# A change to a kernel

A Trainium2 kernel in raw Bass. Each change is traced through the code before it is run; then its result is given, and at the end why.

## The inputs

From the reference program:

~~~python
kernel_name = 'mk_decoder_postln_d1_seqx_r8_cb0b83'
~~~

The reference program's inputs, by name, type and shape:

~~~text
x: float32 [4, 256, 256]
ctx_1024: float32 [4, 256, 128]
L0_attn_Wq: float32 [2048, 256]
L0_attn_Wk: float32 [2048, 256]
L0_attn_Wv: float32 [2048, 256]
L0_attn_Wa: float32 [2048, 256]
L0_attn_ba: float32 [2048]
L0_attn_Wb: float32 [16, 256]
L0_attn_bb: float32 [16]
L0_attn_Wg: float32 [2048, 256]
L0_attn_Wo: float32 [256, 2048]
L0_attn_qc_w: float32 [2048, 1, 4]
L0_attn_qc_b: float32 [2048]
L0_attn_kc_w: float32 [2048, 1, 4]
L0_attn_kc_b: float32 [2048]
L0_attn_vc_w: float32 [2048, 1, 4]
L0_attn_vc_b: float32 [2048]
L0_attn_ln_g: float32 [128]
L0_attn_ln_b: float32 [128]
L0_xattn_in_proj_w: float32 [256, 128]
L0_xattn_conv_w: float32 [256, 1, 4]
L0_xattn_conv_b: float32 [256]
L0_xattn_x_proj_w: float32 [40, 256]
L0_xattn_dt_proj_w: float32 [256, 8]
L0_xattn_dt_proj_b: float32 [256]
L0_xattn_A_log: float32 [256, 16]
L0_xattn_D: float32 [256]
L0_ffn_w1: float32 [1024, 256]
L0_ffn_w2: float32 [1024, 256]
L0_ffn_w3: float32 [256, 1024]
~~~

## The kernel

This version passes the check below. Parts that the changes do not touch are left out, as marked.

~~~python
from contextlib import ExitStack
import numpy as np
import concourse.bass as bass
from concourse import mybir
ALU = mybir.AluOpType
ACT = mybir.ActivationFunctionType
F32 = mybir.dt.float32
BF16 = mybir.dt.bfloat16
AX = mybir.AxisListType.X
P = 128
B, S, HID = 4, 256, 256
T = B * S
H, D = 16, 128
SCALE = D ** -0.5
HG = 4
G = H // HG
NB = HG * B
KT = HID // P
TAPS = 4
EPS = 1e-5
N8 = S // 8
N = 16
BC = 2 * N
SPLIT = 6
NV = 3 * TAPS + 4
def flat(ap):
    return ap.rearrange("p s b -> p (s b)") if len(ap.shape) == 3 else ap.rearrange("p k s b -> p k (s b)")
def lowbit(n):
    return n & -n
RING = 6
def plan_attention():
    steps, grams, merges = [], [("block", 0)], []
    ahead, within = [], []
    for n in range(N8):
        mid = 8 * (n + 1)
        if mid < S:
            merges += [(mid, q) for q in range(lowbit(mid) // 8)]
    taken = done = 0
    for n in range(N8):
        mid = 8 * (n + 1)
        steps.append((mid - 4, 4, 0))
        if mid == S:
            break
        ng = lowbit(mid) // 8
        until = min(len(merges), done + RING)
        until = min(until, max(taken + 3, done + ng))
        ahead.append(list(range(taken, until)))
        taken = until
        grams += [("merge", j) for j in ahead[-1]] + [("block", n + 1)]
        within.append([])
        for q in range(ng):
            steps.append((mid, lowbit(mid), q))
            done += 1
            if taken < min(done + RING, len(merges)) and merges[taken][0] == mid:
                within[-1].append(taken)
                grams.append(("merge", taken))
                taken += 1
            else:
                within[-1].append(None)
    return steps, grams, merges, ahead, within
STEPS, GRAMS, MERGES, AHEAD, WITHIN = plan_attention()
STEP = {s: i for i, s in enumerate(STEPS)}
GRAM = {g: i for i, g in enumerate(GRAMS)}
MERGE = {a: j for j, a in enumerate(MERGES)}
def merge_step(j):
    mid, q = MERGES[j]
    return STEP[(mid, lowbit(mid), q)]
def gram_taker(g):
    return "vec" if g[0] == "block" else "act"
def taken_by(i):
    e = gram_taker(GRAMS[i])
    return e, sum(gram_taker(g) == e for g in GRAMS[:i + 1])
def masked_by_pool(j):
    return lowbit(MERGES[j][0]) <= 16
def pool_masks(j):
    return sum(masked_by_pool(i) for i in range(j + 1))
RESCALE = []
for _n in range(N8):
    if _n:
        RESCALE.append(8 * _n + 4)
    _mid = 8 * (_n + 1)
    if _mid < S and lowbit(_mid) != _mid:
        RESCALE.append(_mid)
Y_ORDER = [(half, b) for half in range(S // P) for b in range(B)]
RESCALED = {mid: i + 1 for i, mid in enumerate(RESCALE)}
def free(ap, offset, dims):
    return bass.AP(ap.tensor, ap.offset + offset, [ap.ap[0]] + dims)
def pairs(t, hl):
    return t[:, :, hl * B:hl * B + B].rearrange("p s b -> p b s")
def columns(block, m, q):
    return block.rearrange("p s b -> p (s b)")[:, q::m // 8]
def attention(nc, ctx, d, sb, sem, bank, c):
    xT = sb("xT", [P, KT, T])
    wall = sb("wall", [P, HG, 4, KT, D])
    wg = sb("wg", [P, HG, KT, D])
    wbT = sb("wbT", [P, KT, 3 * BC])
    vec = sb("vec", [P, HG, NV])
    bb = sb("bb", [P, 1])
    beta = sb("beta", [P, T], BF16)
    pick = sb("pick", [P, HG], BF16)
    wo = sb("wo", [P, HG, HID])
    lnv = sb("lnv", [P, 2])
    K = sb("K", [P, S, NB])
    KQ = sb("KQ", [P, 2, S, NB])
    W = sb("W", [P, S, NB])
    A = sb("A", [P, S, NB])
    RP = sb("RP", [P, 2, S, NB])
    V = sb("V", [P, NB * S + 64])
    V4 = sb("V4", [P, 8, NB])
    E = sb("E", [P, 2, 2, 4, 4 * NB])
    C5 = sb("C5", [P, 2, 2, 5 * NB])
    GH = sb("GH", [P, 2, 2, 4, 4, NB])
    pend = sb("pend", [P, 2, 2, 2, 4 * NB])
    tmp = sb("tmp", [P, 4, NB])
    prod = sb("prod", [P, 8, 4, NB])
    red = sb("red", [P, 2, 4 * NB])
    gm8 = sb("gm8", [P, 2, 2, 8 * NB])
    gmM = sb("gmM", [P, RING, 256])
    VT = sb("VT", [P, 2, P])
    tot = {m: sb(f"tot{m}", [P, S // m, NB]) for m in (4, 8, 16, 32, 64, 128)}
    tot[2] = RP[:, 0, 0:S // 2, :]
    yacc, cst = c.x1, c.cst
    Vr = V[:, 0:NB * S].rearrange("p (s b) -> p s b", b=NB)
    Kf, Of = (t.rearrange("p s b -> p (s b)") for t in (K[:, :, :], RP[:, 1]))
    RAW = B * (S + TAPS - 1)
    raw = [V[:, i * RAW:(i + 1) * RAW].rearrange("p (b s) -> p b s", b=B) for i in range(2)]
    sq = [RP[:, 0].rearrange("p s b -> p (s b)")[:, i * 512:(i + 1) * 512] for i in range(2)]
    sd = V
    b_rest = Kf[:, 0:T]
    b_part = Kf[:, T:T + T // 2].bitcast(BF16)
    BD, GM, TR, RR = bank[0:2], bank[2:4], bank[4:6], bank[6:8]
    PJ = [GM[0], GM[1], TR[0], TR[1]]
    bands = c.ps[:, 0:2 * 512].rearrange("p (x k u f) -> p x k u f", x=2, k=2, u=4)
    bandps = [t[:, :].rearrange("p (k u f) -> p k u f", k=2, u=4) for t in BD]
    s_in = sem("inputs_loaded")
    s_wts = sem("weights_loaded")
    s_late = sem("late_weights_loaded")
    s_arr = sem("engines_arrived")
    s_go = sem("next_group")
    names = ["proj_done", "proj_taken", "conv_done", "silu_done", "decay_ready", "beta_ready",
             "kq_ready", "w_ready", "pads_zero", "gram_done", "gram_vec", "gram_act", "gram_pool", "band_done",
             "gh_ready", "decays_ready", "v4_ready", "v_ready", "turn_done", "turned",
             "merge_done", "merged", "rescaled", "o_ready", "mean_done", "centred", "squared",
             "var_done", "ln_ready", "std_ready", "scaled", "affine_done", "norm_ready", "gate_done", "gate_ready", "y_done", "y_added",
             "dve_step", "pool_step", "affine_ready", "picked"]
    q = {n: sem(n) for n in names}
    s_x1 = sem("x1_step")
    s_x1s = sem("x1_std")
    s_const = sem("constants_set")
    s_bproj, s_braw, s_bsplit = sem("beta_projected"), sem("beta_raw"), sem("beta_split")
    c.s_x1, c.s_go = s_x1, s_go
    all_group_sems = [q[n] for n in names]
    NA = 2 * HG * 2
    def item_of(j):
        if j < NA:
            return j // 4, 3 + (j // 2) % 2, j % 2
        j -= NA
        return j // 6, 2 - (j // 2) % 3, j % 2
    NJ = 5 * HG * 2
    def sync_prog(sp):
        sp.dma_start(xT[:, :, :], d["xT"].rearrange("(k p) t -> p k t", p=P)).then_inc(s_in, 16)
        sp.dma_start(wbT[:, :, :], d["wbT"].rearrange("(k p) h -> p k h", p=P)).then_inc(s_in, 16)
        sp.dma_start(bb[0:3 * BC, :], d["bb"]).then_inc(s_in, 16)
        sp.dma_start(lnv[:, :], d["lnv"]).then_inc(s_in, 16)
        sp.dma_start(cst[:, :], d["cst"]).then_inc(s_in, 16)
        def load_projections(g):
            sp.dma_start(wall[:, :, :, :, :], d["wall"][g]).then_inc(s_wts, 16)
        def load_vectors(g):
            sp.dma_start(vec[:, :, :], d["vec"][g]).then_inc(s_wts, 16)
        def group(g, last):
            sp.dma_start(wg[:, :, :, :], d["wg"][g]).then_inc(s_late, 16)
            sp.dma_start(wo[:, :, :], d["wo"][g]).then_inc(s_late, 16)
            if not last:
                sp.wait_ge(q["proj_done"], NJ)
                load_projections(g + 1)
# ... lines 176 to 187 left out
        with sp.Fori(0, G - 1) as g:
            group(g, False)
        group(G - 1, True)
    def group_end(eng, g):
        eng.drain().then_inc(s_arr, 1)
        eng.wait_ge(s_go, g + 2)
    def pe_prog(pe):
# ... lines 195 to 198 left out
        for half in range(2):
            for kt in range(KT):
                mm = pe.matmul(BD[half][0:3 * BC, :], wbT[:, kt, :], xT[:, kt, 512 * half:512 * half + 512],
                               start=(kt == 0), stop=(kt == KT - 1))
            mm.then_inc(s_bproj, 1)
        pe.wait_ge(s_go, 1)
        with pe.Fori(0, G) as g:
            for j in range(NJ):
# ... lines 207 to 209 left out
                if mat < 4:
                    for kt in range(KT):
                        mm = pe.matmul(PJ[j % 4][:, :], wall[:, hl, mat, kt, :],
                                       xT[:, kt, 512 * half:512 * half + 512],
                                       start=(kt == 0), stop=(kt == KT - 1))
                else:
                    pe.wait_ge(s_bsplit, SPLIT)
                    pe.wait_ge(q["picked"], 1)
                    mm = pe.matmul(PJ[j % 4][:, :], pick[0:3 * BC, hl:hl + 1].broadcast_to([3 * BC, P]),
                                   beta[0:3 * BC, 512 * half:512 * half + 512], start=True, stop=True)
                mm.then_inc(q["proj_done"], 1)
            pe.wait_ge(q["proj_taken"], NJ)
            pe.wait_ge(q["kq_ready"], HG)
            pe.wait_ge(q["silu_done"], 3 * HG)
            def gram(i):
                kind, at = GRAMS[i]
                if i >= 2:
                    e, k = taken_by(i - 2)
                    pe.wait_ge(q["gram_" + e], k)
                mid, qi = (8 * at, 0) if kind == "block" else MERGES[at]
                m = 8 if kind == "block" else lowbit(mid)
                tau = mid if kind == "block" else mid - m
                kk = columns(K[:, tau:tau + m, :], m, qi)
                qq = KQ[:, :, mid:mid + m, qi::m // 8]
                out = GM[i % 2][:, 0:256].rearrange("p (k t b) -> p k t b", k=2, t=m)
                pe.matmul(out, kk, qq, start=True, stop=True).then_inc(q["gram_done"], 1)
            def band(n):
                pe.wait_ge(q["gram_vec"], n + 1)
                if n:
                    pe.wait_ge(q["gh_ready"], n)
                for x in range(2):
                    for u in range(4):
                        mm = pe.matmul(bandps[x][:, :, u, NB * u:],
                                       cst[:, SEL + 4 * x + u:SEL + 4 * x + u + 1].broadcast_to([P, P]),
                                       gm8[:, n % 2, :, NB * (4 * x + u):NB * (4 * x + 4)],
                                       start=(u == 0), stop=(u == 3), skip_group_check=True)
                mm.then_inc(q["band_done"], 1)
            def turn(s):
                mid, m, qi = STEPS[s]
                if m == 4:
                    pe.wait_ge(q["v4_ready"], mid // 8 + 1)
                    src = columns(V4[:, :, :], 8, 0)
                else:
                    if qi == 0:
                        pe.wait_ge(q["v_ready"], mid // 8)
                    src = columns(Vr[:, mid - m:mid, :], m, qi)
                if s >= 2:
                    pe.wait_ge(q["turned"], s - 1)
                pe.transpose(TR[s % 2][:, 0:P], src, ident).then_inc(q["turn_done"], 1)
            def merge(s):
                mid, m, qi = STEPS[s]
                pe.wait_ge(q["turned"], s + 1)
                if s >= 2:
                    pe.wait_ge(q["merged"], s - 1)
                if m == 4:
                    n = mid // 8
                    rhs = gm8[:, n % 2, :, 4 * NB:]
                    out = RR[s % 2][:, 0:8 * NB].rearrange("p (k f) -> p k f", k=2)
                else:
                    j = MERGE[(mid, qi)]
                    if masked_by_pool(j):
                        pe.wait_ge(q["gram_pool"], pool_masks(j))
                    else:
                        pe.wait_ge(q["gram_act"], j + 1)
                    rhs, out = gmM[:, j % RING, :], RR[s % 2][:, 0:256]
                pe.matmul(out, VT[:, s % 2, :], rhs, start=True, stop=True)\
                  .then_inc(q["merge_done"], 1)
            gram(0)
            band(0)
            for n in range(N8):
                if n + 1 < N8:
                    for j in AHEAD[n]:
                        gram(GRAM[("merge", j)])
                    gram(GRAM[("block", n + 1)])
                s = STEP[(8 * n + 4, 4, 0)]
                turn(s)
                merge(s)
                if n + 1 < N8:
                    band(n + 1)
                    mid = 8 * (n + 1)
                    ng = lowbit(mid) // 8
                    s0 = STEP[(mid, lowbit(mid), 0)]
                    turn(s0)
                    for i in range(ng):
                        if i + 1 < ng:
                            turn(s0 + i + 1)
                        merge(s0 + i)
                        if WITHIN[n][i] is not None:
                            gram(GRAM[("merge", WITHIN[n][i])])
            pe.wait_ge(s_late, 32)
            for j in range(2 * HG):
                if j >= 2:
                    pe.wait_ge(q["gate_ready"], j - 1)
                elif j == 0:
                    pe.wait_ge(q["turned"], len(STEPS))
                for kt in range(KT):
                    mm = pe.matmul(TR[j % 2][:, :], wg[:, j // 2, kt, :],
                                   xT[:, kt, 512 * (j % 2):512 * (j % 2) + 512],
                                   start=(kt == 0), stop=(kt == KT - 1))
                mm.then_inc(q["gate_done"], 1)
            pe.wait_ge(q["o_ready"], N8)
            def mean(i):
                if i >= 2:
                    pe.wait_ge(q["centred"], i - 1)
                pe.matmul(BD[i % 2][:, :], ones, Of[:, 512 * i:512 * i + 512],
                          start=True, stop=True).then_inc(q["mean_done"], 1)
            def var(i):
                pe.wait_ge(q["squared"], i + 1)
                if i >= 2:
                    pe.wait_ge(q["ln_ready"], i - 1)
                pe.matmul(GM[i % 2][:, :], ones, sq[i % 2],
                          start=True, stop=True).then_inc(q["var_done"], 1)
            mean(0)
            for i in range(8):
                if i < 7:
                    mean(i + 1)
                var(i)
            pe.wait_ge(q["merged"], len(STEPS))
            for i, (half, b_) in enumerate(Y_ORDER):
                pe.wait_ge(q["norm_ready"], 4 * half + 4)
                if i >= 2:
                    pe.wait_ge(q["y_added"], i - 1)
                for hl in range(HG):
                    mm = pe.matmul(RR[i % 2][:, 0:HID], RP[:, 1, P * half:P * half + P, hl * B + b_],
                                   wo[:, hl, :], start=(hl == 0), stop=(hl == HG - 1))
                mm.then_inc(q["y_done"], 1)
            group_end(pe, g)
    def act_prog(act):
        act.wait_ge(s_in, 16 * 5)
        act.wait_ge(s_const, 2)
        act.wait_ge(s_bproj, 2)
        b2 = c.ps[0:3 * BC, 0:2 * 512]
        act.activation(b_rest[0:3 * BC, :], b2, ACT.Sigmoid, bias=bb[0:3 * BC, :]).then_inc(s_braw, 1)
        act.activation(beta[0:3 * BC, :], b2, ACT.Sigmoid, bias=bb[0:3 * BC, :]).then_inc(s_braw, 1)
        act.wait_ge(s_go, 1)
        with act.Fori(0, G) as g:
            act.wait_ge(q["pads_zero"], 1)
            for j in range(NA):
                hl, mat, half = item_of(j)
                act.wait_ge(q["proj_done"], j + 1)
                dst = pairs(A[:, :, :] if mat == 3 else KQ[:, 0], hl)[:, 2 * half:2 * half + 2, :]
                ps = PJ[j % 4][:, :].rearrange("p (b s) -> p b s", b=2)
                if mat == 3:
                    act.activation(dst, ps, ACT.Sigmoid, bias=vec[:, hl, NV - 1:NV])\
                       .then_inc(q["proj_taken"], 1)
                else:
                    act.copy(dst, ps).then_inc(q["proj_taken"], 1)
            def silu(i):
                hl, mat = i // 3, 2 - i % 3
                act.wait_ge(q["conv_done"], i + 1)
                dst = conv_dst(hl, mat)
                act.activation(dst, dst, ACT.Silu, bias=vec[:, hl, 3 * TAPS + mat:3 * TAPS + mat + 1])\
                   .then_inc(q["silu_done"], 1)
            for j in range(NA, NJ):
                hl, mat, half = item_of(j)
                i = (j - NA) // 2
                act.wait_ge(q["proj_done"], j + 1)
                if i >= 2 and half == 0:
                    act.wait_ge(q["conv_done"], i - 1)
                ps = PJ[j % 4][:, :].rearrange("p (b s) -> p b s", b=2)
                act.copy(raw[i % 2][:, 2 * half:2 * half + 2, TAPS - 1:], ps)\
                   .then_inc(q["affine_ready"], 1)
                act.activation(conv_dst(hl, mat)[:, 2 * half:2 * half + 2, :], ps, ACT.Copy,
                               scale=vec[:, hl, TAPS * mat + 3:TAPS * mat + 4])\
                   .then_inc(q["proj_taken"], 1)
                if half == 1 and i >= 1:
                    silu(i - 1)
            silu(3 * HG - 1)
            def gram_out(j):
                m = lowbit(MERGES[j][0])
                nb = P // m
                i = GRAM[("merge", j)]
                act.wait_ge(q["gram_done"], i + 1)
                if j >= RING:
                    act.wait_ge(q["merge_done"], merge_step(j - RING) + 1)
                if masked_by_pool(j):
                    act.copy(gmM[:, j % RING, :], GM[i % 2][:, 0:256]).then_inc(q["gram_act"], 1)
                    return
                for b_ in range(nb):
                    src = GM[i % 2][:, 0:256].rearrange("p (f b) -> p f b", b=nb)[:, :, b_]
                    dst = gmM[:, j % RING, :].rearrange("p (f b) -> p f b", b=nb)[:, :, b_]
                    keep = SCALE if m == 128 else cst[:, KEEP[m] + b_:KEEP[m] + b_ + 1]
                    ins = act.activation(dst, src, ACT.Copy, scale=keep)
                ins.then_inc(q["gram_act"], 1)
            def grams_out(js):
                for j in js:
                    gram_out(j)
            def turn_out(s):
                act.wait_ge(q["turn_done"], s + 1)
                if s >= 2:
                    act.wait_ge(q["merge_done"], s - 1)
                act.copy(VT[:, s % 2, :], TR[s % 2][:, 0:P]).then_inc(q["turned"], 1)
            for n in range(N8):
# ... lines 403 to 420 left out
            for i in range(8 + 1):
                if i < 8:
                    act.wait_ge(q["centred"], i + 1)
                    if i >= 2:
                        act.wait_ge(q["var_done"], i - 1)
                    act.activation(sq[i % 2], Of[:, 512 * i:512 * i + 512], ACT.Square)\
                       .then_inc(q["squared"], 1)
                if i:
                    act.wait_ge(q["var_done"], i)
# ... lines 430 to 442 left out
    def conv_dst(hl, mat):
        return pairs([KQ[:, 1], K[:, :, :], W[:, :, :]][mat], hl)
    def dve_prog(dve):
        mask8 = cst[:, 128:384]
        cnt = [0]
        def step(ins):
            ins.then_inc(q["dve_step"], 1)
            cnt[0] += 1
        def done():
            dve.wait_ge(q["dve_step"], cnt[0])
# ... lines 453 to 461 left out
        with dve.Fori(0, G) as g:
            cnt[0] = 0
            for i in range(3 * HG):
                hl, mat = i // 3, 2 - i % 3
                dve.wait_ge(q["proj_taken"], NA + 2 * i + 2)
                dve.wait_ge(q["affine_ready"], 2 * i + 2)
                dst = conv_dst(hl, mat)
                for k in range(TAPS - 1):
                    ins = dve.scalar_tensor_tensor(out=dst, in0=raw[i % 2][:, :, k:k + S],
                                                   scalar=vec[:, hl, TAPS * mat + k:TAPS * mat + k + 1],
                                                   in1=dst, op0=ALU.mult, op1=ALU.add)
                    if k < TAPS - 2:
                        step(ins)
# ... lines 475 to 482 left out
            def mask_block(n):
                dve.wait_ge(q["gram_done"], GRAM[("block", n)] + 1)
                if n >= 2:
                    dve.wait_ge(q["merge_done"], STEP[(8 * (n - 2) + 4, 4, 0)] + 1)
                dve.tensor_tensor(gm8[:, n % 2].rearrange("p k f -> p (k f)"),
                                  GM[GRAM[("block", n)] % 2][:, 0:256], mask8, ALU.mult)\
                   .then_inc(q["gram_vec"], 1)
            def weigh_keys(n):
                dve.wait_ge(q["band_done"], n + 1)
                dve.wait_ge(q["decays_ready"], n + 1)
                step(dve.tensor_tensor(GH[:, 0].rearrange("p x u t b -> p x u (t b)")[:, :, 0:3, NB:],
                                       bands[:, :, 0, 0:3, NB:], E[:, n % 2, :, 0:3, 0:3 * NB], ALU.mult))
            def weigh_queries(n):
                dve.tensor_tensor(GH[:, 1].rearrange("p x u t b -> p x (u t b)"),
                                  bands[:, :, 1].rearrange("p x u f -> p x (u f)"),
                                  E[:, n % 2].rearrange("p x u f -> p x (u f)"), ALU.mult)\
                   .then_inc(q["gh_ready"], 1)
            def solve4(n, x):
                t = 8 * n + 4 * x
                r = n % 2
                if (n, x) != (0, 0):
                    c5 = free(C5[:, r, x, 0:1], 0, [[NB, 2], [1, 4 * NB]])
                    step(dve.tensor_tensor(pend[:, r, x], flat(RP[:, :, t:t + 4, :]), c5, ALU.mult))
                    done()
                    w4 = flat(W[:, t:t + 4, :])
                    step(dve.tensor_tensor(w4, w4, pend[:, r, x, 0], ALU.add))
                    done()
                else:
                    step(dve.memset(pend[:, r, x], 0.0))
                for u in range(3):
                    k = 3 - u
                    step(dve.tensor_tensor(tmp[:, 0:k, :], GH[:, 0, x, u, u + 1:4, :],
                                           W[:, t + u:t + u + 1, :].broadcast_to([P, k, NB]), ALU.mult))
                    done()
                    rest = flat(W[:, t + u + 1:t + 4, :])
                    step(dve.tensor_tensor(rest, rest, flat(tmp[:, 0:k, :]), ALU.add))
                    done()
            def to_end(dst, n, x):
                t = 8 * n + 4 * x
                return dve.tensor_tensor(dst, W[:, t:t + 4, :], E[:, n % 2, x, :, 3 * NB:], ALU.mult)
            def weigh_outputs(n):
                uu = free(W[:, 8 * n:8 * n + 1, :], 0, [[NB, 8], [0, 4], [1, NB]])
                step(dve.tensor_tensor(prod[:, :, :, :],
                                       GH[:, 1].rearrange("p x u t b -> p (x u) t b"), uu, ALU.mult))
            def sum_outputs():
                step(dve.tensor_reduce(red[:, :, :], prod[:, :, :, :].rearrange("p (x u) t b -> p x (t b) u", x=2),
                                       AX, ALU.add))
            def outputs(n):
                t = 8 * n
                dve.tensor_tensor(RP[:, 1, t:t + 8, :].rearrange("p (x t) b -> p x (t b)", x=2),
                                  red[:, :, :], pend[:, n % 2, :, 1], ALU.add).then_inc(q["o_ready"], 1)
            def take(s):
                mid, m, qi = STEPS[s]
                dve.wait_ge(q["merge_done"], s + 1)
                if m == 4:
                    dst = flat(RP[:, :, mid:mid + 4, :])
                    src = RR[s % 2][:, 0:8 * NB].rearrange("p (k f) -> p k f", k=2)
                else:
                    dst = RP[:, :, mid:mid + m, qi::m // 8]
                    src = RR[s % 2][:, 0:256].rearrange("p (k t b) -> p k t b", k=2, t=m)
                if mid in RESCALED:
                    dve.wait_ge(q["rescaled"], RESCALED[mid])
                    dve.tensor_tensor(dst, dst, src, ALU.add).then_inc(q["merged"], 1)
                else:
                    dve.tensor_copy(dst, src).then_inc(q["merged"], 1)
            mask_block(0)
            weigh_keys(0)
            done()
            for n in range(N8):
                if n:
                    dve.wait_ge(q["merged"], STEP[(8 * n, lowbit(8 * n), 0)] + lowbit(8 * n) // 8)
                solve4(n, 0)
                if n >= 1:
                    dve.wait_ge(q["merge_done"], STEP[(8 * n - 4, 4, 0)] + 1)
                to_end(V4[:, 0:4, :], n, 0).then_inc(q["v4_ready"], 1)
                if n + 1 < N8:
                    mask_block(n + 1)
                weigh_queries(n)
                if n:
                    outputs(n - 1)
                s = STEP[(8 * n + 4, 4, 0)]
                take(s)
                dve.wait_ge(q["merged"], s + 1)
                solve4(n, 1)
                mid = 8 * (n + 1)
                if mid < S:
                    step(to_end(Vr[:, mid - 4:mid, :], n, 1))
                    ins = dve.tensor_tensor(Vr[:, mid - 8:mid - 4, :], V4[:, 0:4, :],
                                            tot[4][:, 2 * n + 1:2 * n + 2, :].broadcast_to([P, 4, NB]),
                                            ALU.mult)
                    m = 8
                    while mid % (2 * m) == 0:
                        step(ins)
                        done()
                        reg = Vr[:, mid - 2 * m:mid - m, :]
                        ins = dve.tensor_tensor(reg, reg, tot[m][:, mid // m - 1:mid // m, :]
                                                .broadcast_to([P, m, NB]), ALU.mult)
                        m *= 2
                    ins.then_inc(q["v_ready"], 1)
                dve.wait_ge(q["gh_ready"], n + 1)
                weigh_outputs(n)
                if mid < S:
                    weigh_keys(n + 1)
                done()
                sum_outputs()
                if mid < S:
                    for i in range(lowbit(mid) // 8):
                        take(STEP[(mid, lowbit(mid), i)])
            done()
            outputs(N8 - 1)
            def centre(i):
                o = Of[:, 512 * i:512 * i + 512]
                dve.wait_ge(q["mean_done"], i + 1)
                dve.tensor_tensor(o, o, BD[i % 2][:, :], ALU.subtract).then_inc(q["centred"], 1)
            def scale(i):
                o = Of[:, 512 * i:512 * i + 512]
                dve.wait_ge(q["std_ready"], i + 1)
                dve.wait_ge(q["centred"], i + 1)
                dve.tensor_tensor(o, o, sd[:, 512 * i:512 * i + 512], ALU.mult).then_inc(q["scaled"], 1)
            def gate(i):
                o = Of[:, 512 * i:512 * i + 512]
                dve.wait_ge(q["affine_done"], i + 1)
                dve.wait_ge(q["gate_ready"], 8)
                dve.tensor_tensor(o, o, Kf[:, 512 * i:512 * i + 512], ALU.mult).then_inc(q["norm_ready"], 1)
            for i in range(8):
                centre(i)
# ... lines 609 to 614 left out
            for i, (half, b_) in enumerate(Y_ORDER):
                yt = yacc[:, 2 * b_ + half, :]
                dve.wait_ge(q["y_done"], i + 1)
                dve.tensor_tensor(yt, yt, RR[i % 2][:, 0:HID], ALU.add).then_inc(q["y_added"], 1)
            group_end(dve, g)
        layernorm(dve, c, s_x1, s_x1s, yacc)
    def pool_prog(pool):
        mask8, mask16 = cst[:, 128:384], cst[:, 384:640]
        cnt = [0]
        def step(ins):
            ins.then_inc(q["pool_step"], 1)
            cnt[0] += 1
            pool.wait_ge(q["pool_step"], cnt[0])
# ... lines 628 to 635 left out
        with pool.Fori(0, G) as g:
# ... lines 637 to 639 left out
            ins.then_inc(q["pads_zero"], 1)
            pool.tensor_copy(pick[0:3 * BC, :], cst[0:3 * BC, bass.ds(g * HG + PICK, HG)])\
                .then_inc(q["picked"], 1)
            pool.wait_ge(q["proj_taken"], NA)
# ... lines 644 to 647 left out
            for hl in range(HG):
                pool.wait_ge(q["silu_done"], 3 * hl + 1)
                w = pairs(W[:, :, :], hl)
                pool.tensor_tensor(w, w, pairs(KQ[:, 0], hl), ALU.mult).then_inc(q["w_ready"], 1)
            def decays(n):
                if n >= 2:
                    pool.wait_ge(q["v_ready"], n - 1)
                r = n % 2
                e, c5, a = E[:, r, 0, 0, 0:1], C5[:, r, 0, 0:1], A[:, 0, 0:1]
                t0 = 8 * n
                def pair(off, k):
                    return free(e, off * NB, [[256, 2], [64 + NB, k], [1, NB]])
                def dec(off, k):
                    return free(a, (t0 + off) * NB, [[4 * NB, 2], [NB, k], [1, NB]])
                step(pool.tensor_copy(pair(1, 3), dec(1, 3)))
                step(pool.tensor_tensor(pair(2, 2), pair(1, 2), dec(2, 2), ALU.mult))
                step(pool.tensor_tensor(pair(3, 1), pair(2, 1), dec(3, 1), ALU.mult))
                pool.tensor_tensor(free(c5, NB, [[5 * NB, 2], [NB, 4], [1, NB]]),
                                   free(e, 0, [[256, 2], [NB, 4], [1, NB]]),
                                   free(a, t0 * NB, [[4 * NB, 2], [0, 4], [1, NB]]), ALU.mult)\
                    .then_inc(q["decays_ready"], 1)
            def rescale(mid):
                m = lowbit(mid)
                par = mid - m
                pool.wait_ge(q["merged"], STEP[(par, lowbit(par), 0)] + max(1, lowbit(par) // 8))
                reg = RP[:, :, mid:mid + m, :]
                t = free(tot[m][:, par // m:par // m + 1, :], 0, [[0, 2], [0, m], [1, NB]])
                ins = pool.tensor_tensor(reg, reg, t, ALU.mult)
                ins.then_inc(q["rescaled"], 1)
            def mask_merges(js):
                for j in js:
                    if masked_by_pool(j):
                        pool.wait_ge(q["gram_act"], j + 1)
                        pool.tensor_tensor(gmM[:, j % RING, :], gmM[:, j % RING, :],
                                           mask8 if lowbit(MERGES[j][0]) == 8 else mask16, ALU.mult)\
                            .then_inc(q["gram_pool"], 1)
            decays(0)
            for n in range(N8):
                if n:
                    rescale(8 * n + 4)
                if n + 1 < N8:
                    decays(n + 1)
                mid = 8 * (n + 1)
                if mid in RESCALED and mid < S:
                    rescale(mid)
                if n + 1 < N8:
                    mask_merges(AHEAD[n])
            group_end(pool, g)
    s_pm = sem("pool_memsets")
    return sync_prog, pe_prog, act_prog, dve_prog, pool_prog, s_in, s_x1, s_x1s
def split_rows(dve, parts, rest, part, signal):
    n = 0
    def step(ins):
        nonlocal n
        ins.then_inc(signal, 1)
        n += 1
        dve.wait_ge(signal, n)
    mid, low = slice(BC, 2 * BC), slice(2 * BC, 3 * BC)
    dve.tensor_tensor(rest[mid, :], rest[mid, :], parts[mid, :], ALU.subtract).then_inc(signal, 1)
    n += 1
    step(dve.tensor_tensor(rest[low, :], rest[low, :], parts[low, :], ALU.subtract))
    dve.tensor_copy(parts[mid, :], rest[mid, :]).then_inc(signal, 1)
    n += 1
    step(dve.tensor_copy(part[low, :], rest[low, :]))
    step(dve.tensor_tensor(rest[low, :], rest[low, :], part[low, :], ALU.subtract))
    dve.tensor_copy(parts[low, :], rest[low, :]).then_inc(signal, 1)
def layernorm(dve, c, s_step, s_std, y):
    n = 0
    def step(ins):
        nonlocal n
        ins.then_inc(s_step, 1)
        n += 1
        dve.wait_ge(s_step, n)
# ... lines 721 to 733 left out
LN_STEPS = 2 * (T // P)
LN_ALL = LN_STEPS + 1 + T // P
DM = 128
R = 8
ET = HID // P
MV = TAPS + 3 + N
FF = 4 * HID
FT = FF // P
NT = T // P
MAGIC = 1.5 * 2.0 ** 23
LOG1P = [1.0 / (2 * k + 1) for k in range(1, 7)]
def mamba(nc, d, sb, sem, bank, c):
    ctxT = sb("ctxT", [P, T])
    winT = sb("winT", [P, HID])
    xpT = sb("xpT", [P, ET, R + 3 * BC])
    dtT = sb("dtT", [P, HID])
    mv = sb("mvec", [P, ET, MV])
# ... lines 751 to 753 left out
    parts = sb("m_parts", [P, T], BF16)
    pick = sb("m_pick", [P, BC], BF16)
    dt = sb("m_dt", [P, ET * T])
    e = sb("m_e", [P, ET * T])
# ... lines 758 to 765 left out
    rest = s2[:, 0:T]
    part = s[:, 0:T // 2].bitcast(BF16)
    hC = sb("m_hC", [P, 2, T])
    zs = sb("m_zs", [P, NT, HID])
# ... lines 770 to 774 left out
    NIN = 5
    def loads(sp):
        sp.dma_start(ctxT[:, :], d["ctxT"]).then_inc(q["m_in"], 16)
        sp.dma_start(winT[:, :], d["winT"]).then_inc(q["m_in"], 16)
        sp.dma_start(xpT[:, :, :], d["xpT"].rearrange("(k p) r -> p k r", p=P)).then_inc(q["m_in"], 16)
        sp.dma_start(dtT[0:R, :], d["dtT"]).then_inc(q["m_in"], 16)
        sp.dma_start(mv[:, :, :], d["mvec"]).then_inc(q["m_in"], 16)
# ... lines 782 to 790 left out
        for cols, rows, first in ((slice(R, R + 3 * BC), 3 * BC, 4), (slice(0, R), R, 6)):
# ... lines 792 to 824 left out
    def act_prog(act, weight_sums):
# ... lines 826 to 835 left out
        for et in range(ET):
            act.wait_ge(q["m_conv"], et + 1)
            act.activation(u[:, et], u[:, et], ACT.Silu, bias=mv[:, et, TAPS:TAPS + 1])\
               .then_inc(q["m_u_ready"], 1)
        act.copy(pick[0:3 * BC, :], c.cst[0:3 * BC, PICK:PICK + BC]).then_inc(q["m_bc_raw"], 1)
        act.wait_ge(q["m_xd_done"], 2)
        act.copy(rest[0:3 * BC, :], c.ps[0:3 * BC, 4 * 512:6 * 512]).then_inc(q["m_bc_raw"], 1)
        act.copy(parts[0:3 * BC, :], c.ps[0:3 * BC, 4 * 512:6 * 512]).then_inc(q["m_bc_raw"], 1)
        act.wait_ge(q["m_xd_done"], 4)
        for half in range(2):
# ... lines 846 to 870 left out
    def dve_prog(dve):
        cnt = [0]
        def step(ins):
            ins.then_inc(q["m_step"], 1)
            cnt[0] += 1
            dve.wait_ge(q["m_step"], cnt[0])
# ... lines 877 to 885 left out
        for et in range(ET):
            dve.wait_ge(q["m_u_ready"], et + 1)
            dve.tensor_scalar(y[:, et * T:(et + 1) * T], uf[:, et * T:(et + 1) * T],
                              mv[:, et, TAPS + 2:TAPS + 3], None, ALU.mult).then_inc(q["m_hC_free"], 1)
        dve.wait_ge(q["m_bc_raw"], 3)
        split_rows(dve, parts, rest, part, q["m_parts_ready"])
# ... lines 892 to 903 left out
        dve.scalar_tensor_tensor(out=dt[:, :], in0=e[:, :], scalar=2.0, in1=dt[:, :],
                                 op0=ALU.mult, op1=ALU.add).then_inc(q["m_dt_ready"], 1)
        dve.tensor_scalar(negA[:, :], negA[:, :], -1.0, None, ALU.mult).then_inc(q["m_dt_ready"], 1)
        dve.wait_ge(q["m_dt_ready"], 2)
        dve.tensor_tensor(du[:, :], dt[:, :], uf, ALU.mult).then_inc(q["m_du"], 1)
# ... lines 909 to 913 left out
        with dve.Fori(0, ET) as et:
            def inputs(n):
                k = n % 2
                dve.wait_ge(q["m_b_done"], et * N + (n + 1))
                dve.tensor_tensor(dBu[:, k], du[:, bass.ds(et * T, T)], c.ps[:, 2048 * k:2048 * k + T], ALU.mult)\
                   .then_inc(q["m_dBu"], 1)
            dve.wait_ge(q["m_dA_free"], et * N + 2)
            inputs(0)
            for n in range(N):
# ... lines 923 to 926 left out
                dve.tensor_tensor_scan(out=h[:, k], data0=dA[:, k].rearrange("p b s -> p (b s)"), data1=dBu[:, k],
                                       initial=0.0, op0=ALU.mult, op1=ALU.add).then_inc(q["m_dA_free"], 1)
                if n + 1 < N:
                    if n:
# ... lines 931 to 948 left out
    def pool_prog(pool):
        pool.memset(raw[:, :, :, 0:TAPS - 1], 0.0).then_inc(q["m_pads"], 1)
        pool.wait_ge(q["m_hC_free"], 2)
        with pool.Fori(0, ET) as et:
            for n in range(N):
                pool.wait_ge(q["m_hC"], et * N + (n + 3))
                pool.sem_inc(q["m_seen"], 1)
                ys = y[:, bass.ds(et * T, T)]
                pool.tensor_tensor(ys, ys, hC[:, n % 2], ALU.add).then_inc(q["m_acc"], 1)
                pool.wait_ge(q["m_acc"], et * N + (n + 1))
                pool.sem_inc(q["m_hC_free"], 1)
    return loads, pe_prog, act_prog, dve_prog, pool_prog
def ffn(nc, d, sb, sem, bank, c):
# ... lines 962 to 984 left out
    TP = bank[4][:, :].bitcast(BF16)
    def loads(sp):
        sp.dma_start(wf["w1"][:, :].rearrange("p (k f) -> p k f", k=KT),
                     d["w1T"].rearrange("(k p) f -> p k f", p=P)).then_inc(q["w"], 16)
        sp.dma_start(wf["w2"][:, :].rearrange("p (k f) -> p k f", k=KT),
                     d["w2T"].rearrange("(k p) f -> p k f", p=P)).then_inc(q["w"], 16)
        sp.dma_start(wf["w3"][:, :].rearrange("p (k f) -> p k f", k=FT),
                     d["w3T"].rearrange("(k p) f -> p k f", p=P)).then_inc(q["w"], 16)
    def w_act(act):
        act.wait_ge(q["w"], 48)
        for i, k in enumerate(("w1", "w2", "w3")):
            if i:
                act.wait_ge(q["wsum"], i)
            act.activation(junk, wf[k][:, :], ACT.Abs, accum_out=wsum[:, i:i + 1]).then_inc(q["wsum"], 1)
        act.copy(identb[:, :], c.cst[:, 0:P]).then_inc(q["const"], 1)
    def w_pe(pe):
        pe.wait_ge(q["wsum"], 3)
        pe.matmul(bank[0][:, 0:3], c.ones, wsum[:, :], start=True, stop=True).then_inc(q["wmean"], 1)
    def w_dve(dve):
        n = 0
        def step(ins):
            nonlocal n
            ins.then_inc(q["wstep"], 1)
            n += 1
            dve.wait_ge(q["wstep"], n)
# ... lines 1010 to 1012 left out
        for i, k in enumerate(("w1", "w2", "w3")):
            step(dve.tensor_scalar(wf[k][:, :], wf[k][:, :], wscale[:, i:i + 1], MAGIC, ALU.mult, ALU.add))
            step(dve.tensor_scalar(wf[k][:, :], wf[k][:, :], MAGIC + 1, MAGIC - 1, ALU.min, ALU.max))
            dve.tensor_scalar(wq[k][:, :], wf[k][:, :], MAGIC, None, ALU.subtract).then_inc(q["wq"], 1)
    def root(pool, dst, src, scale, eps, signal):
        pool.tensor_scalar(dst, src, scale, eps, ALU.mult, ALU.add).then_inc(q["pool"], 1)
    def pool_prog(pool):
        n = 0
        pool.memset(col[:, 0:1], -0.5).then_inc(q["const"], 1)
        pool.wait_ge(q["const"], 2)
        pool.wait_ge(q["ssq"], NT)
        pool.tensor_scalar(rr, ssq, 1.0 / HID, 1e-6, ALU.mult, ALU.add).then_inc(q["pool"], 1)
        pool.wait_ge(q["pool"], 1)
        pool.tensor_tensor(rr, rr, col[:, 0:1].broadcast_to([P, NT]), ALU.pow).then_inc(q["rms"], 1)
        with pool.Fori(0, NT) as tb:
# ... lines 1028 to 1033 left out
            pool.tensor_tensor(hr, hr, col[:, 0:1], ALU.pow).then_inc(q["hrms"], 1)
    def quantise(dve, dst, work, src, r, s_, step):
        step(dve.tensor_scalar(work, src, r, s_, ALU.mult, ALU.mult))
        step(dve.tensor_scalar(work, work, MAGIC, MAGIC + 127, ALU.add, ALU.min))
        return dve.tensor_scalar(dst, work, MAGIC - 128, MAGIC, ALU.max, ALU.subtract)
    def dve_prog(dve):
        n = 0
        def step(ins):
            nonlocal n
            ins.then_inc(q["step"], 1)
            n += 1
            dve.wait_ge(q["step"], n)
# ... lines 1046 to 1061 left out
        def front(tb):
            at = (lambda a: a[:, tb:tb + 1]) if isinstance(tb, int) else (lambda a: a[:, bass.ds(tb, 1)])
            k = [0]
            K_ = 7
            def hstep(ins):
                ins.then_inc(q["hstep"], 1)
                k[0] += 1
                dve.wait_ge(q["hstep"], tb * K_ + k[0])
# ... lines 1070 to 1083 left out
        def back(tb):
            at = (lambda a: a[:, tb:tb + 1]) if isinstance(tb, int) else (lambda a: a[:, bass.ds(tb, 1)])
            xt = x2[:, :, :].rearrange("p n h -> p (n h)")[:, bass.ds(tb * HID, HID)]
            dve.wait_ge(q["y"], tb + 1)
            dve.scalar_tensor_tensor(out=xt, in0=bank[5][:, 0:HID], scalar=at(d3), in1=xt,
                                     op0=ALU.mult, op1=ALU.add).then_inc(q["x3"], 1)
            dve.wait_ge(q["x3"], tb + 1)
            dve.sem_inc(q["y_free"], 1)
# ... lines 1092 to 1096 left out
    def act_prog(act):
# ... lines 1098 to 1103 left out
        for tb in range(NT):
            act.wait_ge(q["turn"], tb + 1)
            src = bank[6 + tb % 2][:, :].bitcast(BF16)[:, 0:KT * P].rearrange("p (k t) -> p k t", k=KT)
            act.copy(xqT[:, :, P * tb:P * tb + P], src).then_inc(q["xqT"], 1)
        def front(tb):
            act.wait_ge(q["h"], tb + 1)
            act.activation(s1[:, :], c.ps[:, 0:1024], ACT.Silu, scale=d1[:, bass.ds(tb, 1)])\
               .then_inc(q["silu"], 1)
            act.wait_ge(q["hb"], tb + 1)
            act.activation(hsq[:, :], hb[:, :], ACT.Square, accum_out=hss)\
               .then_inc(q["hssq"], 1)
            act.wait_ge(q["hturn"], tb + 1)
            act.copy(hqT[:, :], TP).then_inc(q["hqT"], 1)
# ... lines 1117 to 1131 left out
        def up(tb):
            pe.wait_ge(q["h_free"], tb + 1)
            for i, k in enumerate(("w1", "w2")):
                for half in range(2):
                    for kt in range(KT):
                        mm = pe.matmul(bank[2 * i + half][:, :],
                                       xqT[:, :, :].rearrange("p k t -> p (k t)")[:, bass.ds(tb * P + kt * T, P)],
                                       wq[k][:, kt * FF + 512 * half:kt * FF + 512 * half + 512],
                                       start=(kt == 0), stop=(kt == KT - 1))
            mm.then_inc(q["h"], 1)
        def down(tb):
            pe.wait_ge(q["hq"], tb + 1)
            for j in range(FT):
                mm = pe.transpose(TP[:, j * P:j * P + P], hq[:, j * P:j * P + P], identb[:, :])
            mm.then_inc(q["hturn"], 1)
            pe.wait_ge(q["hqT"], tb + 1)
            pe.wait_ge(q["y_free"], tb + 1)
            for j in range(FT):
                mm = pe.matmul(bank[5][:, 0:HID], hqT[:, j * P:j * P + P], wq["w3"][:, j * HID:j * HID + HID],
                               start=(j == 0), stop=(j == FT - 1))
            mm.then_inc(q["y"], 1)
# ... lines 1153 to 1158 left out
SEL = 640
KEEP = {32: SEL + 8, 64: SEL + 12}
PICK = SEL + 14
NCST = PICK + BC
class Shared:
    pass
def build(nc, d, out):
    with ExitStack() as ctx:
        def alloc(stack):
            return lambda name, shape, dt=F32: stack.enter_context(nc.sbuf_tensor(name, shape, dt))
        def sem(name):
            return ctx.enter_context(nc.semaphore(name))
        sb = alloc(ctx)
        c = Shared()
        c.ps = ctx.enter_context(nc.psum_tensor("psum", [P, 8 * 512], F32))
        bank = [c.ps[:, 512 * i:512 * i + 512] for i in range(8)]
# ... lines 1175 to 1193 left out
        def root(act, s_step, s_std):
            act.wait_ge(s_step, LN_STEPS)
            act.activation(c.rstd[:, :], c.mv[:, :, 1], ACT.Sqrt, bias=c.eps5).then_inc(s_std, 1)
        @block.sync
        def _(sp):
            sp.dma_start(c.x1[:, :, :], d["x"].rearrange("(n p) h -> p n h", p=P)).then_inc(c.s_tok, 16)
            a_sync(sp)
            m_load(sp)
            f_load(sp)
            sp.wait_ge(s_x3, LN_ALL)
            sp.dma_start(out.rearrange("b s h -> (b s) h").rearrange("(n p) h -> p n h", p=P),
                         c.x1[:, :, :]).then_inc(s_out, 16)
            sp.wait_ge(s_out, 16)
        @block.tensor
        def _(pe):
            a_pe(pe)
            m_pe(pe)
            pe.wait_ge(c.s_x2, 1)
            w_pe(pe)
            f_pe(pe)
        @block.scalar
        def _(act):
            a_act(act)
            root(act, s_x1, s_x1s)
            m_act(act, w_act)
            root(act, c.s_x2, s_x2s)
            f_act(act)
            root(act, s_x3, s_x3s)
        @block.vector
        def _(dve):
            a_dve(dve)
            m_dve(dve)
            layernorm(dve, c, c.s_x2, s_x2s, c.x1)
            w_dve(dve)
            f_dve(dve)
            layernorm(dve, c, s_x3, s_x3s, c.x1)
        @block.gpsimd
        def _(pool):
            a_pool(pool)
            m_pool(pool)
            f_pool(pool)
# ... lines 1235 to 1248 left out
def thrice(rows):
    out = np.zeros((3, BC) + rows.shape[1:], rows.dtype)
    out[:, :rows.shape[0]] = rows
    return out.reshape((3 * BC,) + rows.shape[1:])
def kernel(**inp):
# ... lines 1254 to 1288 left out
    d = {k[3:]: nc.dram_tensor(k, v.shape, _mybir.dt.from_np(v.dtype), kind="ExternalInput").ap()
         for k, v in arrays.items()}
    out = nc.dram_tensor("out", (B, S, HID), F32, kind="ExternalOutput").ap()
# ... lines 1292 to 1295 left out
~~~

## The check

Each version is built for the chip and then run in the instruction-level simulator with its race detector on. The run must end, and the outputs must be finite and agree with the reference within bounds. A version can fail by a data race, a semaphore race, a deadlock, NaN or inf, wrong values, a read of memory that it has not written, or a refusal by the build. The simulator fills memory that was never written with NaN and refuses most reads of bytes that still belong to an earlier tile. The race detector takes semaphore waits and drains, with what follows from them, as order. Queue order serves between TensorE's matmuls and transposes, except in the row-tile case below; on another engine it does not order a compute instruction's write after an earlier compute instruction's read, whatever the distance. It also counts as data races, when nothing orders them, two engines on one PSUM bank and 32-partition quadrant, reads included; two matmuls from different row tiles of one tiling mode into one bank and quadrant; and two Pool instructions in which different Q7 cores both read or both write the same 16 partitions, the cores being counted from each operand's start partition. A wait on an engine's compute instruction covers its earlier compute instructions. Most reads of SBUF or PSUM bytes last written under another tensor's name are refused, padding included.

## Change 1, to the kernel above

~~~diff
--- before.py
+++ after.py
@@ -27,7 +27,7 @@
     return ap.rearrange("p s b -> p (s b)") if len(ap.shape) == 3 else ap.rearrange("p k s b -> p k (s b)")
 def lowbit(n):
     return n & -n
-RING = 6
+RING = 8
 def plan_attention():
     steps, grams, merges = [], [("block", 0)], []
     ahead, within = [], []
@@ -65,6 +65,10 @@
 def merge_step(j):
     mid, q = MERGES[j]
     return STEP[(mid, lowbit(mid), q)]
+def in_halves(m):
+    return m in (8, 16)
+def firsts(s):
+    return sum(in_halves(m) for _, m, _ in STEPS[:s + 1])
 def gram_taker(g):
     return "vec" if g[0] == "block" else "act"
 def taken_by(i):
@@ -93,7 +97,6 @@
     xT = sb("xT", [P, KT, T])
     wall = sb("wall", [P, HG, 4, KT, D])
     wg = sb("wg", [P, HG, KT, D])
-    wbT = sb("wbT", [P, KT, 3 * BC])
     vec = sb("vec", [P, HG, NV])
     bb = sb("bb", [P, 1])
     beta = sb("beta", [P, T], BF16)
@@ -105,7 +108,7 @@
     W = sb("W", [P, S, NB])
     A = sb("A", [P, S, NB])
     RP = sb("RP", [P, 2, S, NB])
-    V = sb("V", [P, NB * S + 64])
+    V = sb("V", [P, NB * S])
     V4 = sb("V4", [P, 8, NB])
     E = sb("E", [P, 2, 2, 4, 4 * NB])
     C5 = sb("C5", [P, 2, 2, 5 * NB])
@@ -126,6 +129,7 @@
     raw = [V[:, i * RAW:(i + 1) * RAW].rearrange("p (b s) -> p b s", b=B) for i in range(2)]
     sq = [RP[:, 0].rearrange("p s b -> p (s b)")[:, i * 512:(i + 1) * 512] for i in range(2)]
     sd = V
+    wbT = W[:, :, :].rearrange("p s b -> p (s b)")[:, 0:KT * 3 * BC].rearrange("p (k r) -> p k r", k=KT)
     b_rest = Kf[:, 0:T]
     b_part = Kf[:, T:T + T // 2].bitcast(BF16)
     BD, GM, TR, RR = bank[0:2], bank[2:4], bank[4:6], bank[6:8]
@@ -140,7 +144,7 @@
     names = ["proj_done", "proj_taken", "conv_done", "silu_done", "decay_ready", "beta_ready",
              "kq_ready", "w_ready", "pads_zero", "gram_done", "gram_vec", "gram_act", "gram_pool", "band_done",
              "gh_ready", "decays_ready", "v4_ready", "v_ready", "turn_done", "turned",
-             "merge_done", "merged", "rescaled", "o_ready", "mean_done", "centred", "squared",
+             "merge_done", "merged", "first_done", "first_merged", "rescaled", "o_ready", "mean_done", "centred", "squared",
              "var_done", "ln_ready", "std_ready", "scaled", "affine_done", "norm_ready", "gate_done", "gate_ready", "y_done", "y_added",
              "dve_step", "pool_step", "affine_ready", "picked"]
     q = {n: sem(n) for n in names}
@@ -256,7 +260,7 @@
                 if s >= 2:
                     pe.wait_ge(q["turned"], s - 1)
                 pe.transpose(TR[s % 2][:, 0:P], src, ident).then_inc(q["turn_done"], 1)
-            def merge(s):
+            def merge(s, first=False):
                 mid, m, qi = STEPS[s]
                 pe.wait_ge(q["turned"], s + 1)
                 if s >= 2:
@@ -272,8 +276,13 @@
                     else:
                         pe.wait_ge(q["gram_act"], j + 1)
                     rhs, out = gmM[:, j % RING, :], RR[s % 2][:, 0:256]
+                    if in_halves(m):
+                        rhs = rhs.rearrange("p (k f) -> p k f", k=2)
+                        out = out.rearrange("p (k f) -> p k f", k=2)
+                        part = slice(0, 4 * P // m) if first else slice(4 * P // m, P)
+                        rhs, out = rhs[:, :, part], out[:, :, part]
                 pe.matmul(out, VT[:, s % 2, :], rhs, start=True, stop=True)\
-                  .then_inc(q["merge_done"], 1)
+                  .then_inc(q["first_done" if first else "merge_done"], 1)
             gram(0)
             band(0)
             for n in range(N8):
@@ -293,9 +302,16 @@
                     for i in range(ng):
                         if i + 1 < ng:
                             turn(s0 + i + 1)
+                        if in_halves(8 * ng):
+                            merge(s0 + i, first=True)
+                            continue
                         merge(s0 + i)
                         if WITHIN[n][i] is not None:
                             gram(GRAM[("merge", WITHIN[n][i])])
+                    if in_halves(8 * ng):
+                        assert WITHIN[n] == [None] * ng
+                        for i in range(ng):
+                            merge(s0 + i)
             pe.wait_ge(s_late, 32)
             for j in range(2 * HG):
                 if j >= 2:
@@ -531,30 +547,42 @@
                 t = 8 * n
                 dve.tensor_tensor(RP[:, 1, t:t + 8, :].rearrange("p (x t) b -> p x (t b)", x=2),
                                   red[:, :, :], pend[:, n % 2, :, 1], ALU.add).then_inc(q["o_ready"], 1)
-            def take(s):
+            def take(s, first=False):
                 mid, m, qi = STEPS[s]
-                dve.wait_ge(q["merge_done"], s + 1)
+                dve.wait_ge(q["first_done"] if first else q["merge_done"], firsts(s) if first else s + 1)
                 if m == 4:
                     dst = flat(RP[:, :, mid:mid + 4, :])
                     src = RR[s % 2][:, 0:8 * NB].rearrange("p (k f) -> p k f", k=2)
                 else:
                     dst = RP[:, :, mid:mid + m, qi::m // 8]
                     src = RR[s % 2][:, 0:256].rearrange("p (k t b) -> p k t b", k=2, t=m)
+                    if in_halves(m):
+                        part = slice(0, 4) if first else slice(4, m)
+                        dst, src = dst[:, :, part], src[:, :, part]
+                signal = q["first_merged"] if first else q["merged"]
                 if mid in RESCALED:
                     dve.wait_ge(q["rescaled"], RESCALED[mid])
-                    dve.tensor_tensor(dst, dst, src, ALU.add).then_inc(q["merged"], 1)
+                    dve.tensor_tensor(dst, dst, src, ALU.add).then_inc(signal, 1)
                 else:
-                    dve.tensor_copy(dst, src).then_inc(q["merged"], 1)
+                    dve.tensor_copy(dst, src).then_inc(signal, 1)
             mask_block(0)
             weigh_keys(0)
             done()
             for n in range(N8):
                 if n:
-                    dve.wait_ge(q["merged"], STEP[(8 * n, lowbit(8 * n), 0)] + lowbit(8 * n) // 8)
+                    m = lowbit(8 * n)
+                    last = STEP[(8 * n, m, 0)] + m // 8 - 1
+                    if in_halves(m):
+                        dve.wait_ge(q["first_merged"], firsts(last))
+                    else:
+                        dve.wait_ge(q["merged"], last + 1)
                 solve4(n, 0)
                 if n >= 1:
                     dve.wait_ge(q["merge_done"], STEP[(8 * n - 4, 4, 0)] + 1)
                 to_end(V4[:, 0:4, :], n, 0).then_inc(q["v4_ready"], 1)
+                if n and in_halves(lowbit(8 * n)):
+                    for i in range(lowbit(8 * n) // 8):
+                        take(STEP[(8 * n, lowbit(8 * n), 0)] + i)
                 if n + 1 < N8:
                     mask_block(n + 1)
                 weigh_queries(n)
@@ -587,7 +615,7 @@
                 sum_outputs()
                 if mid < S:
                     for i in range(lowbit(mid) // 8):
-                        take(STEP[(mid, lowbit(mid), i)])
+                        take(STEP[(mid, lowbit(mid), i)], first=in_halves(lowbit(mid)))
             done()
             outputs(N8 - 1)
             def centre(i):
@@ -683,10 +711,10 @@
                             .then_inc(q["gram_pool"], 1)
             decays(0)
             for n in range(N8):
+                if n + 1 < N8:
+                    decays(n + 1)
                 if n:
                     rescale(8 * n + 4)
-                if n + 1 < N8:
-                    decays(n + 1)
                 mid = 8 * (n + 1)
                 if mid in RESCALED and mid < S:
                     rescale(mid)
~~~

### Trace

1. Hunks in order.
 - `RING` 6 to 8: `gmM` becomes [P,8,256]; the plans `AHEAD`, `WITHIN` and the slots `j % RING` shift.
 - New helpers `in_halves` (m 8 or 16) and `firsts(s)`.
 - `wbT` loses its own tensor and becomes a view of the first 192 columns of `W`.
 - `V` loses 64 columns.
 - New semaphores `first_done`, `first_merged`.
 - PE `merge(s, first)`: for m 8 or 16 it writes only some columns of `RR[s % 2]`. The PE loop issues all first parts, then all second parts.
 - DVE `take(s, first)` and the loop: first parts are taken at the end of iteration n-1, second parts after `to_end` of iteration n.
 - Pool: `decays(n + 1)` moves ahead of `rescale(8 * n + 4)`.

2. RING. Does the new `assert WITHIN[n] == [None] * ng` hold? For n=0, ng=1, done=0, taken=0: until = min(8, max(3,1)) = 3. Merge 0 (mid 8) is taken, and `merges[3]` belongs to mid 24, so the entry is None. In general taken reaches at least done+ng when ng <= 8, so for ng 1 or 2 every merge of that mid is already taken and `merges[taken][0] == mid` is false. The assertion holds. At mid 128, ng=16, eight come ahead and the rest within, each gram j after merge j-8.
 The ACT wait `merge_done >= merge_step(j - RING) + 1` concerns merges with index below done, all issued earlier on PE, second parts included, so that wait forms no cycle with PE.

3. Space. Bytes per partition of the printed tensors: xT 8192, wall 16384, wg 4096, vec 256, beta 2048, wo 4096, K 16384, KQ 32768, W 16384, A 16384, RP 32768, V 16384, V4 512, E 4096, C5 1280, GH 4096, pend 2048, tmp 256, prod 2048, red 512, gm8 2048, gmM 8192, VT 1024, tot 8064, giving 200320. x1 (taken as 8192) and cst (686 columns, 2744) give 211256; bb, pick and lnv are small. Against about 212,800 about 1.5 KiB remains. Growth is +2048 -768 -256 = +1024. The remaining `Shared` tensors are in lines left out of build, so the total cannot be closed; no overflow is shown.

4. `wbT` inside `W`. The bytes keep the name of `W`, so name ownership is sound. Who overwrites them, and when? The first `W` writer is ACT's `activation(conv_dst(hl, 2)...)` in group 0. ACT has waited `s_bproj >= 2`, which PE raises on the completion of each half's last matmul reading `wbT`. DVE's writes to `W` follow `proj_taken`, Pool's follow `silu_done`. The DMA write precedes PE's read through the start of pe_prog, lines 195 to 198 left out. Pool's memsets at 628 to 635 are unseen too. Every printed access is ordered.

5. `V` at 4096 columns. `Vr` and `sd` use exactly 0:4096; `raw` ends at 2*1036 = 2072. No printed access touches the removed 64.

6. Shapes. m=8: f=128 per k, `slice(0, 64)` is 4 steps of 16 columns; m=16: `slice(0, 32)` is 4 steps of 8. DVE's `slice(0, 4)` on t agrees with both. Each matmul output stays in 256 columns of one bank. `start=True` on the second part clears the bits of the whole bank, but not the data (the Trainium skill, PSUM page), so the first part's values survive.

7. Are the two parts kept apart in the bank between PE and DVE? Run n=0. STEPS[0]=(4,4,0), STEPS[1]=(8,8,0), ng=1. PE order: turn(0), merge(0), band(1), turn(1), `merge(1, first=True)`, then `merge(1)`.
 - `merge(1, first=True)` waits `turned >= 2` and the masked gram, writes RR[1] (bank 7), columns 0:64 and 128:192, and raises `first_done` to 1.
 - `merge(1)` waits `turned >= 2` and the same `gram_pool` value. s=1, so there is no `merged` wait. It writes RR[1] columns 64:128 and 192:256. Nothing there waits for `first_merged`.
 - DVE `take(1, first=True)` waits `first_done >= firsts(1)` = 1, and for mid 8 no rescale wait (8 = lowbit(8), not in RESCALED). It then reads bank 7, all 128 partitions, with `tensor_copy`.
 Does the read wait for the second matmul? Its only wait is on the first's semaphore; `merge_done >= 2` is waited for only in the next iteration's `take(1)`. DVE's earlier waits in n=0, `band_done >= 2` included, concern PE instructions issued before the first part.
 Does the second matmul wait for the read? `first_merged` is waited for only by DVE, at the start of the next iteration.
 So PE's write and DVE's read of bank 7, quadrants 0 to 3, are unordered. The columns are disjoint, but the Trainium skill's PSUM page says that an access at another address of the same bank and quadrant still collides.

8. Middle trip, n=1, mid=16, s0=3, ng=2. PE issues first(3), first(4), second(3), second(4). Second(3) waits `merged >= 2`, second(4) waits `merged >= 3`, both met by takes before `solve4(1, 1)`. DVE's `take(3, first)` and `take(4, first)` again have only `first_done` behind them. At n=1 a `rescaled` wait may apply where mid is in RESCALED, but it comes from Pool and concerns earlier merges; it orders neither side. The same open pair recurs at each such mid. The last trip with ng=1 (mid 248) has the same shape.

9. Deadlock. In iteration n=1 DVE waits `first_merged >= 1`, raised by its own earlier take, then `merge_done >= 1`. `take(1)` waits `merge_done >= 2`, already free to come. Pool's `rescale(12)` waits `merged >= STEP(8)+1 = 2`, raised by that take, before DVE's `take(2)` needs `rescaled`. Moved `decays(n + 1)` waits `v_ready >= n`, raised in iteration n-1. No cycle appears.

10. Rows read early. `solve4(n, 0)` reads RP rows 8n to 8n+3, the first part, after `first_merged`. Rows 8n+4 onwards are read after the second take and the 4-step's `merged` wait. Values look right.

11. Weighing. The fault in step 7 rests wholly on printed waits and is present from the first group, n=0, on every schedule as a missing order. Space is the only earlier obstacle and no overflow is shown. The forecast is a race report on the PSUM bank of `RR[1]`, between the second matmul of a halved merge and DVE's take of its first part.

Verdict before the run: it fails with a data race (chance of passing: 4 in 100).

### Result

The version failed with a data race.

~~~text
PsumBankConflict: PSUM bank conflict (core 0): DVE READ(psum) and the earlier PE WRITE(psum) both use PSUM bank 7, partitions 0-31, and nothing orders them: the earlier instruction is PE instruction #102 and engine DVE is only synchronized with PE instructions through #101.
Prior Instruction I-379 :  PE Matmult wait:S[gram_pool]>=1 out=[dt.float32@psum_set+3648:[[4096, 128], [128, 2], [1, 64]]] in=[dt.float32@gmM_set+64:[[2048, 128], [128, 2], [1, 64]], dt.float32@VT_set+128:[[256, 128], [1, 128]]] start_tensor_calc=True stop_tensor_calc=True tile_size=(128, 128) tile_position=(0, 0)  update:S[merge_done]++1
Current Instruction I-3413 : DVE TensorCopy wait:S[first_done]>=1 out=[dt.float32@RP_set+128:[[8192, 128], [4096, 2], [1, 64]]] in=[dt.float32@psum_set+3584:[[4096, 128], [128, 2], [1, 64]]]  update:S[first_merged]++1
~~~

## Trying a fix

Step 7 found this: I-379 is the second matmul of step 1 (`merge_done`), I-3413 is `take(1, first=True)`, both on bank 7, `RR[1]`. Each second part has to wait in `merge` until `first_merged` counts the take of its own first part; one place serves every halved step.

~~~diff
--- before.py
+++ after.py
@@ -281,4 +281,6 @@
                         out = out.rearrange("p (k f) -> p k f", k=2)
                         part = slice(0, 4 * P // m) if first else slice(4 * P // m, P)
+                        if not first:
+                            pe.wait_ge(q["first_merged"], firsts(s))
                         rhs, out = rhs[:, :, part], out[:, :, part]
                 pe.matmul(out, VT[:, s % 2, :], rhs, start=True, stop=True)\
~~~

The second matmul now follows DVE's read of the first columns, and the later take already waits for `merge_done`. The new risk is a cycle: the first takes need only `first_done` and `rescaled`, which no second part of the same step feeds, and `band(n + 1)` is issued earlier. For two steps, both first matmuls precede both waits. Left-out ACT lines, or a fault hidden behind this one, remain the main doubt. Chance of passing: 87 in 100.

The patched version passed the check.

The run confirms that the added wait closes the reported race and makes no deadlock, and that the outputs agree; the patched version was not run on a chip. The patch cures the fault and keeps the halved products. It gives up the overlap of a slice's second matmul with DVE's read of its first part, which one bank forbids anyway. No other printed place needs mending. The moved `decays`, `RING` and the space savings were not tested alone.

## Why change 1 failed

The deciding rule is printed in the check and in the Trainium skill's PSUM page: two engines on one PSUM bank and quadrant must be ordered, even at disjoint columns. In the `RING = 6` kernel one matmul wrote each product, and `take` waited for `merge_done`.

A chip would be exposed to harm: the page reports wrong reads and status 1004 when such accesses overlap (this kernel not run on a chip).

The trace in hindsight. The forecast of the trace was right, and step 7 decided it.

Step 8 says "At n=1 a `rescaled` wait may apply"; there mid is 16 = `lowbit(16)`, so it is not in `RESCALE` and `take(3, first=True)` has no such wait.

Steps 3 and 4 rest partly on left-out lines (`Shared` tensors, the start of pe_prog, Pool's memsets). The first result settles the space doubt of step 3, since the program was built and ran. It stopped too early to settle steps 9 and 10; the pass of the patched version bears out their conclusions, no cycle and right values, with the added wait in place.

To carry over. When one PSUM product is split into two matmuls so that another engine can read the first part early, check that the second write goes to another bank, or to other 32-partition quadrants, or is ordered with that read; disjoint columns of one bank and quadrant do not separate them.
